# A change to a kernel

A Trainium2 kernel in raw Bass. Each change is traced through the code before it is run; then its result is given, and at the end why.

## The kernel

This version passes the check below. Parts that the changes do not touch are left out, as marked.

~~~python
import concourse.bass as bass
from concourse import mybir
from contextlib import ExitStack
def build(nc, a, out):
    fp32 = mybir.dt.float32
    bf16 = mybir.dt.bfloat16
    u32 = mybir.dt.uint32
    ALU = mybir.AluOpType
    ACT = mybir.ActivationFunctionType
    AX = mybir.AxisListType
    x_dram, wr_dram = a["L0_attn_x"], a["L0_ffn_Wr"]
    B, S, D = x_dram.shape
    P = 128
    T = B * S
    NT = T // P
    BT = S // P
# ... lines 17 to 24 left out
    H1, DH = 16, 8
    SC1 = float(DH) ** -0.5
# ... lines 27 to 29 left out
    GH = 4
    NG = B * H1 // GH
    KQ = 72
    KM = KQ + 3
    NSORT = NT + E1 - 1
    NEG = -1.0e30
    STEPS = []
    for qc in range(S // 512):
# ... lines 38 to 40 left out
    NSTEP = len(STEPS)
    UNITS = []
    for u in range(8):
        UNITS += [(u // 2, 1, 4 + 2 * (u % 2)), (u // 2, 1, 5 + 2 * (u % 2)), (2 * (u // 4), 2, u % 4)]
# ... lines 45 to 51 stand in the diff
    def gathered(n):
        m = sum(1 if STEPS[i % NSTEP][2] == STEPS[i % NSTEP][1] * P else 2 for i in range(OUT0 + 1, n))
        return min(NT, m)
    def units_before(n):
        return min(NG * NU, NU + 2 + 3 * n, AHEAD + 2 * n)
    ctx = ExitStack()
    with ctx:
# ... lines 59 to 65 left out
        NACC = 4
        acc_rows = nc.dram_tensor("acc_rows", [NACC * T, D], fp32, kind="Internal").ap()
        q_scr = nc.dram_tensor("q_scr", [B, 3, NG // B, DH, GH * S], bf16, kind="Internal").ap()
        k_scr = nc.dram_tensor("k_scr", [B, 3, NG // B, DH, GH * S], bf16, kind="Internal").ap()
        m_scr = nc.dram_tensor("m_scr", [NG, 3 * GH * BT, P], bf16, kind="Internal").ap()
        xs_rows = nc.dram_tensor("xs_rows", [NSORT * P, D], fp32, kind="Internal").ap()
        ys_rows = nc.dram_tensor("ys_rows", [NSORT * P, D], fp32, kind="Internal").ap()
# ... lines 73 to 76 left out
        qk_mem = sb("qk_mem", [P, 2, T])
        qT, kT = qk_mem[:, 0, :], qk_mem[:, 1, :]
# ... lines 79 to 94 left out
        logits = mem1[:, 0:S]
# ... lines 96 to 111 left out
        probs = mem1[:, S:3 * S].rearrange("p (a s) -> p a s", a=2)
        probsT = mem1[:, 3 * S:5 * S].rearrange("p (a s) -> p a s", a=2)
# ... lines 114 to 124 left out
        b2p = mem1[0:2, S:S + NP * D].rearrange("p (n d) -> p n d", d=D)
        xg = mem1[:, 5 * S:5 * S + NP * D].rearrange("p (n d) -> p n d", d=D)
# ... lines 127 to 132 left out
        accs = w1r_flat[:, 0:NACC * T].rearrange("p (a t d) -> p a t d", a=NACC, d=D)
        identb = sb("identb", [P, P], bf16)
        causal = sb("causal", [P, P], bf16)
        before = sb("before", [P, P], bf16)
# ... lines 137 to 156 left out
        latT = w1r_flat[0:2 * LAT, NACC * T:NACC * T + T]
        parts_mem = w2s_flat.bitcast(bf16)
        parts = [parts_mem[:, 3 * T * i:3 * T * i + 3 * T].rearrange("p (a t) -> p a t", a=3) for i in range(2)]
        stack_mem = w1r_flat.bitcast(bf16)
        SM = GH * S
        def stack(side, g):
            o = (2 * (g % 3) + side) * SM
            return stack_mem[:, o:o + SM].rearrange("p (j t) -> p j t", j=GH)
        pr1 = qk_mem[:, :, :].rearrange("p a t -> p (a t)").rearrange("p (r j t) -> p r j t", r=2, j=GH)
        v_ext = xnT[:, :].rearrange("p (a t j c) -> p a t j c", a=2, t=BT, j=GH)
# ... lines 167 to 175 left out
        negm = sb("negm", [P, GH, BT])
        negr = sb("negr", [P, GH, BT])
        mparts = sb("mparts", [P, 3, GH, BT], bf16)
        mrows = sb("mrows", [3 * GH * BT, P], bf16)
        rden = sb("rden", [P, 4, GH])
# ... lines 181 to 186 left out
        tile_c = hb[:, 0, 0:NSORT * E1].rearrange("p (j e) -> p j e", e=E1)
# ... lines 188 to 193 left out
        iota_j = sb("iota_j", [P, NSORT])
        tile_f = sb("tile_f", [P, NSORT])
        tile_e = sb("tile_e", [P, NSORT], mybir.dt.int32)
# ... lines 197 to 199 left out
        pS = pb("pS", [P, 2, S])
        pT = pb("pT", [P, 2, 512])
        pM = pb("pM", [P, 512])
        pH = pb("pH", [P, 512])
        names = ("s_const s_xrows s_zero s_ones "
                 "s_st s_mv s_ve s_sd s_rstd s_xn s_wload s_wrload s_bload s_b1load s_b2load s_w2load "
                 "s_wtr s_wt s_xtr s_xt s_vo0 s_vo0e s_lg s_lgc s_pj s_pje_a s_pje_v "
                 "s_S s_max s_nm s_exp s_tr s_ev s_pv s_ri s_fin "
                 "s_t1 s_t2 s_t3 s_tf s_hb s_sl s_we s_wn s_ctr s_cc s_so "
                 "s_k1 s_w1load s_b1load1 s_cload s_wall s_xs0 s_silu s_x1 s_af s_rt s_oh s_rk s_rkc "
                 "s_q1 s_q1e s_la s_lae s_kk s_kke s_vv s_v1e s_cp s_sub s_scr "
# ... lines 211 to 217 stand in the diff
        s_w1 = [sem(f"s_w1_{i}") for i in range(RING)]
        s_sc = [sem(f"s_sc{i}") for i in range(2)]
        s_stk = [sem(f"s_stk{i}") for i in range(3)]
        s_ysd = [sem(f"s_ysd{i}") for i in range(2)]
# ... lines 222 to 226 left out
        acc_t = acc_rows.rearrange("(a t p) d -> p a t d", p=P, a=NACC)
        w1_v = a["L0_ffn_W1"].rearrange("e s d m -> d (e s) m")
        w2_v = a["L0_ffn_W2"].rearrange("e s m k -> m (e s) k")
        def ffn_part(n):
            m = n - FFN0
            return (m // 3, m % 3) if 0 <= m < 3 * NSORT else (-1, -1)
        def sel_count(n):
            return sum(1 for m in range(n + 1) if STEPS[m % NSTEP][2] == STEPS[m % NSTEP][1] * P)
        def ends(n):
            if n < 0 or n >= NG * NSTEP:
                return -1
            qc, kt = STEPS[n % NSTEP][:2]
            return 2 * (n // NSTEP) + qc if kt == 4 * qc + 3 else -1
        def ffn_count(n):
            return min(max(n - FFN0, 0), 3 * NSORT)
        def wait_ffn(eng, m):
# ... lines 243 to 249 stand in the diff
                sp.dma_start(x_sb[:, 4 * c:4 * c + 4, :], x_t[:, 4 * c:4 * c + 4, :]).then_inc(s_x[c], 16)
            for j in range(4):
                w = a[("L0_attn_w_q", "L0_attn_w_k", "L0_attn_w_v", "L0_attn_w_out")[j]]
                sp.dma_start(w_in[:, j, :], w).then_inc(sm["s_wload"], 16)
# ... lines 254 to 283 left out
            sp.dma_start(xs_t[:, NT:NSORT, :], zer[:, 0:NSORT - NT, :]).then_inc(sm["s_xs0"], 16)
            for j in range(NACC):
                sp.dma_start(acc_t[:, j, :, :], zeros[:, :, :]).then_inc(sm["s_accz"], 16)
# ... lines 287 to 300 left out
            for p in range(RING, NP):
                sp.wait_ge(sm["s_h"], p - RING + 1)
# ... lines 303 to 305 left out
            sp.wait_ge(sm["s_h"], NP)
            for c in range(4):
                for j in range(NACC):
                    sp.dma_start(accs[:, j, 4 * c:4 * c + 4, :], acc_t[:, j, 4 * c:4 * c + 4, :]).then_inc(s_x[c], 16)
# ... lines 310 to 315 left out
            def load_stack(g):
                b, g4 = g // (NG // B), g % (NG // B)
                sp.wait_ge(sm["s_scr"], 16 * 6 * (b + 1))
                if g < 3:
                    sp.wait_ge(sm["s_vo"], g + 1)
                if g == 2:
                    sp.wait_ge(sm["s_vv"], NC)
# ... lines 323 to 341 stand in the diff
                sp.wait_ge(sm["s_mte"], g + 1)
                sp.dma_start(m_scr[g], mrows[:, :]).then_inc(sm["s_mscr"], 16)
                sp.wait_ge(sm["s_mscr"], 16 * (g + 1))
                sp.dma_start(stack(0, g)[KQ:KM, :, :].rearrange("p j t -> p (j t)"),
# ... lines 346 to 355 left out
            for n in range(NG * NSTEP + 2):
                g = (n + 4) // NSTEP
                if (n + 4) % NSTEP == 0 and g < NG:
                    store_m(g)
                if n % NSTEP == 0 and n // NSTEP + 2 < NG and n:
                    load_stack(n // NSTEP + 2)
                j, sub = ffn_part(n)
                if sub == 0 and j + 3 < NSORT:
# ... lines 364 to 366 left out
                if sub == 2:
                    sp.wait_ge(sm["s_fce"], j + 1)
                    sp.dma_start(ys_rows[j * P:j * P + P, :], ys_sb[:, j % 2, :]).then_inc(s_ysd[j % 2], 16)
            for c in range(4):
                sp.wait_ge(sm["s_fin2"], 2 * c + 2)
                sp.dma_start(out_t[:, 4 * c:4 * c + 4, :], x_sb[:, 4 * c:4 * c + 4, :]).then_inc(sm["s_out"], 16)
            for i in range(2):
                sp.wait_ge(s_ysd[i], 16 * ((NSORT + 1 - i) // 2))
# ... lines 375 to 377 left out
            sp.wait_ge(sm["s_accz"], 16 * NACC)
            sp.wait_ge(sm["s_out"], 64)
        @block.gpsimd
        def _(pool):
# ... lines 382 to 391 left out
            pool.iota(iota_j[:, :], [[1, NSORT]], base=0, channel_multiplier=0, allow_small_or_imprecise_dtypes=True).then_inc(sm["s_k1"], 1)
# ... lines 393 to 415 left out
            pool.wait_ge(sm["s_accz"], 16 * NACC)
            for p in range(NP):
                if p + 6 < NP:
                    gather(p + 6)
                pool.wait_ge(sm["s_ysc"], p + 1)
                if p >= 2:
                    pool.wait_ge(s_sc[p % 2], 16 * (p // 2))
                pool.indirect_dma_start(out=acc_rows,
                                        out_offset=bass.IndirectOffsetOnAxis(ap=s_idx[:, p:p + 1], axis=0),
                                        in_=y_sb[:, p % 4, :], in_offset=None,
                                        compute_op=ALU.add).then_inc(s_sc[p % 2], 16)
            def build_v(g):
                if g >= 2:
                    pool.wait_ge(sm["s_pv1"], NSTEP * (g - 1))
# ... lines 430 to 435 stand in the diff
            pool.wait_ge(sm["s_v1e"], NC)
            pool.wait_ge(sm["s_vv"], NC)
            pool.wait_ge(sm["s_vo"], 3)
            pool.memset(xnT[:, :], 0.0).then_inc(sm["s_vz"], 1)
            pool.wait_ge(sm["s_vz"], 1)
            pool.memset(v_ext[:, :, :, :, DH:DH + 1], 1.0).then_inc(sm["s_vz"], 1)
# ... lines 442 to 451 left out
            for n in range(NG * NSTEP + 2):
                if n < NG * NSTEP:
                    qc, kt, q0, cols = STEPS[n % NSTEP]
                    if q0 == kt * P:
                        pool.wait_ge(sm["s_e1"], GH * n + GH)
                        blk_ = pr1[:, n % 2, :, 0:P]
                        pool.affine_select(out=blk_, in_=blk_, compare_op=ALU.is_ge, fill=0.0, base=0,
                                           pattern=[[0, GH], [1, P]], channel_multiplier=-1).then_inc(sm["s_sel"], 1)
                for t in range(2 * n + 2, 2 * n + 4) if 2 * n + 2 < NT else ():
                    sort_tile(t)
                if n % NSTEP == NSTEP - 3 and 2 <= n // NSTEP + 1 < NG:
                    build_v(n // NSTEP + 1)
                if n == OUT0 + 1:
                    for i in range(2):
                        pool.wait_ge(s_ysd[i], 16 * ((NSORT + 1 - i) // 2))
# ... lines 467 to 470 left out
        def _(pe):
# ... lines 472 to 529 left out
            def scores(i):
# ... lines 531 to 537 left out
                for h in range(2):
                    last = nc.tensor.matmul(pS[:, i % 2, h * 512:h * 512 + 512], qT[:, i * P:i * P + P],
                                            kT[:, b * S + h * 512:b * S + h * 512 + 512], start=True, stop=True)
# ... lines 541 to 577 left out
            def spread(p):
                pe.wait_ge(s_g[p % 4], 16 * (p // 4 + 1))
                if p >= 2:
                    pe.wait_ge(sm["s_xge"], p - 1)
                nc.tensor.transpose(pT[:, p % 2, 0:P], xg[:, p, :], ident[:, :]).then_inc(sm["s_xgt"], 1)
            def up(p):
                pe.wait_ge(sm["s_xge"], p + 1)
                pe.wait_ge(s_w1[p % RING], 16 * (p // RING + 1))
                if p >= 2:
                    pe.wait_ge(sm["s_hr"], p - 1)
# ... lines 588 to 590 left out
                last.then_inc(sm["s_h"], 1)
            def turn_h(p):
                pe.wait_ge(sm["s_hr"], p + 1)
                if p >= 2:
                    pe.wait_ge(sm["s_hbias"], p - 1)
                for s in range(NS):
                    last = nc.tensor.transpose(pS[:, p % 2, 512 + P * s:512 + P * s + P], hb[:, p % 2, P * s:P * s + P], ident[:, :])
                last.then_inc(sm["s_ht"], 1)
            def down(p):
                pe.wait_ge(sm["s_gelu"], p + 1)
# ... lines 601 to 605 left out
                if p >= 2:
                    pe.wait_ge(sm["s_ysc"], p - 1)
# ... lines 608 to 615 left out
                last.then_inc(sm["s_y"], 1)
# ... lines 617 to 629 left out
            pe.wait_ge(sm["s_ysc"], NP - 1)
# ... lines 631 to 643 left out
            def make_qk(b):
                for c in (2 * b, 2 * b + 1):
                    pe.wait_ge(sm["s_xt"], NC + c + 1)
                    if b:
                        pe.wait_ge(sm["s_q1e"], c - 1)
# ... lines 649 to 653 left out
                for c in (2 * b, 2 * b + 1):
                    if b:
                        pe.wait_ge(sm["s_kke"], c - 1)
# ... lines 657 to 673 left out
            pe.wait_ge(sm["s_q1e"], NC)
# ... lines 675 to 685 left out
            def unit(u):
                g = u // NU
                j, heads, qt = UNITS[u % NU]
                if u % NU == 0:
                    stack_ready(pe, g)
                if u == 0:
                    pe.wait_ge(sm["s_kke"], NC)
                    pe.wait_ge(sm["s_rt"], 1)
                if u >= 2:
                    pe.wait_ge(sm["s_um"], u - 1)
                keys = (qt + 1) * P
                if heads == 2:
                    spans = [(j, 0, 0, keys), (j + 1, 512, 0, keys)]
                else:
                    spans = [(j, 0, 0, 512), (j, 512, 512, keys - 512)]
                for h, at, k0, w in spans:
                    diag = heads == 2 or k0
                    last = nc.tensor.matmul(pS[:, u % 2, at:at + w], stack(0, g)[0:KQ, h, qt * P:qt * P + P],
                                            stack(1, g)[0:KQ, h, k0:k0 + w], start=True, stop=not diag)
                    if diag:
                        last = nc.tensor.matmul(pS[:, u % 2, at + w - P:at + w], identb[:, :], causal[:, :],
                                                start=False, stop=True)
                last.then_inc(sm["s_u"], 1)
            def turn_m(g):
                pe.wait_ge(sm["s_msp"], 5 * g + 5)
                nc.tensor.transpose(pH[:, :].bitcast(bf16)[0:3 * GH * BT, 0:P],
                                    mparts[:, :, :, :].rearrange("p a j t -> p (a j t)"), identb[:, :]).then_inc(sm["s_mt"], 1)
            def score(n, j):
                e = GH * n + j
# ... lines 715 to 718 left out
                if n == SPREAD0:
                    pe.wait_ge(sm["s_um"], NG * NU)
                elif n > SPREAD0:
                    pe.wait_ge(sm["s_e1"], e - GH + 1)
# ... lines 723 to 725 left out
                nc.tensor.matmul(bank, stack(1, g)[0:KM, j, kt * P:kt * P + P],
                                 stack(0, g)[0:KM, j, q0:q0 + cols], start=True, stop=True).then_inc(sm["s_s1"], 1)
            def weigh(n):
                g = n // NSTEP
                qc, kt, q0, cols = STEPS[n % NSTEP]
                pe.wait_ge(sm["s_e1"], GH * n + GH)
# ... lines 732 to 737 left out
                for j in range(GH):
# ... lines 739 to 742 left out
            def turn_acc(r):
                pe.wait_ge(sm["s_ace"], r + 1)
                for t in range(4):
                    last = nc.tensor.transpose(pM[:, t * P:t * P + P], acc_sb[:, r % 2, t * P:t * P + P], ident[:, :])
                last.then_inc(sm["s_tr1"], 1)
            def ffn(j, sub):
                if sub == 0:
# ... lines 750 to 753 left out
                elif sub == 1:
# ... lines 755 to 765 left out
                    last.then_inc(sm["s_fc"], 1)
            def turn_heads(c):
                pe.wait_ge(sm["s_nrm"], NG * (c // 2 + 1) - 1 + c % 2)
                if c:
# ... lines 770 to 775 stand in the diff
            def project1(c):
                pe.wait_ge(sm["s_ote"], c + 1)
                for t in range(4):
                    last = nc.tensor.matmul(pH[:, t * P:t * P + P], hs[:, c % 2, t * P:t * P + P], wo1[:, :],
                                            start=True, stop=True)
                last.then_inc(sm["s_pj1"], 1)
            for u in range(NU):
                unit(u)
# ... lines 784 to 786 left out
            for u in range(NU, units_before(0)):
                unit(u)
            pe.wait_ge(sm["s_rkc"], 1)
            for n in range(NG * NSTEP + 2):
                last_step = n >= NG * NSTEP
                units = range(units_before(n), units_before(n + 1))
                if not last_step:
                    score(n, 0)
                for u in units[:1]:
# ... lines 796 to 805 stand in the diff
                    if ffn_count(n):
                        wait_ffn(pe, ffn_count(n))
                    turn_m((n + 4) // NSTEP)
                if not last_step:
                    score(n, 3)
                if 1 <= n <= NG * NSTEP:
                    weigh(n - 1)
                j, sub = ffn_part(n)
                if sub >= 0:
                    pe.wait_ge(sm["s_mte"], min(NG, 1 + (n + 4) // NSTEP))
                    ffn(j, sub)
# ... lines 817 to 824 left out
        def _(dve):
            def ln_var(turn_, tiles, first=None):
# ... lines 827 to 830 left out
                if first is not None:
                    dve.wait_ge(sm["s_mv"], turn_ * NT + n1)
                    nc.vector.tensor_scalar(var_e[:, first:n1], mv[:, first:n1, 1], EPS, None, ALU.add).then_inc(sm["s_ve"], 1)
            def ln_rstd(k, n0, n1):
# ... lines 835 to 842 left out
                nc.vector.tensor_scalar(nw_, nw_, -0.5, 1.5, ALU.mult, ALU.add).then_inc(sm["s_rstd"], 1)
# ... lines 844 to 846 left out
            def ln_apply(tiles, src, dst):
                for t in tiles:
                    nc.vector.tensor_scalar(dst[:, t, :], src[:, t, :], mv[:, t, 0:1], rstd[:, t:t + 1],
                                            ALU.subtract, ALU.mult).then_inc(sm["s_xn"], 1)
            def route_a(dve):
# ... lines 852 to 854 left out
                wide = amax[:, :].unsqueeze(2).to_broadcast([P, NT, E1])
# ... lines 856 to 858 left out
                em = em8[:, :].unsqueeze(1).to_broadcast([P, NT, E1])
# ... lines 860 to 863 left out
                em_w = emin[:, :].unsqueeze(2).to_broadcast([P, NT, E1])
# ... lines 865 to 869 left out
            def route_b(dve):
# ... lines 871 to 877 left out
                src = rank[:, 1, :, :]
                for k in range(4):
                    sh, dst = 1 << k, cum[:, k % 2, :, :]
                    step(nc.vector.tensor_copy(dst[:, 0:sh, :], src[:, 0:sh, :]))
                    step(nc.vector.tensor_tensor(dst[:, sh:NT, :], src[:, sh:NT, :], src[:, 0:NT - sh, :], ALU.add))
                    src = dst
                count = src[:, NT - 1, :].unsqueeze(2).to_broadcast([P, E1, NT])
                step(nc.vector.tensor_tensor(full[:, :, :], count, m128[:, :].unsqueeze(1).to_broadcast([P, E1, NT]), ALU.is_gt))
                step(nc.vector.tensor_reduce(ctile[:, 0, :], full[:, :, :], AX.X, ALU.add))
                step(nc.vector.tensor_copy(ctile[:, 1, :], ctile[:, 0, :]))
                for e in range(1, E1):
                    step(nc.vector.tensor_tensor(ctile[:, 1, e:e + 1], ctile[:, 1, e:e + 1], ctile[:, 1, e - 1:e], ALU.add))
                step(nc.vector.tensor_tensor(ctile[:, 2, :], ctile[:, 1, :], ctile[:, 0, :], ALU.subtract))
                base = ctile[:, 2, :].unsqueeze(1).to_broadcast([P, NT, E1])
                step(nc.vector.tensor_tensor(cand[:, :, :], src, rank[:, 1, :, :], ALU.subtract))
                step(nc.vector.scalar_tensor_tensor(cand[:, :, :], base, float(P), cand[:, :, :], ALU.mult, ALU.add))
                nc.vector.tensor_tensor(tile_c[:, :, :], ctile[:, 1, :].unsqueeze(1).to_broadcast([P, NSORT, E1]),
                                        iota_j[:, :].unsqueeze(2).to_broadcast([P, NSORT, E1]), ALU.is_le).then_inc(sm["s_te"], 1)
                dve.wait_ge(sm["s_te"], 1)
                nc.vector.tensor_reduce(tile_f[:, :], tile_c[:, :, :], AX.X, ALU.add).then_inc(sm["s_te"], 1)
# ... lines 898 to 900 left out
                nc.vector.tensor_tensor(cand[:, :, :], cand[:, :, :], rank[:, 0, :, :], ALU.add).then_inc(sm["s_te"], 1)
# ... lines 902 to 904 left out
                nc.vector.tensor_reduce(pos_f[:, :], cand[:, :, :], AX.X, ALU.add).then_inc(sm["s_te"], 1)
# ... lines 906 to 908 left out
            nc.vector.memset(half_off[64:P, :], float(S)).then_inc(sm["s_ones"], 1)
# ... lines 910 to 913 left out
            for h in range(2):
                for c in (2 * h, 2 * h + 1):
                    dve.wait_ge(s_x[c], 16)
# ... lines 917 to 924 left out
            nc.vector.tensor_tensor(bvo[:, 0, :], pH[:, P:2 * P], bvo[:, 1, :], ALU.add).then_inc(sm["s_vo0e"], 1)
# ... lines 926 to 935 left out
            for dst_, src_ in ((brow_p, brow_qk[:, :]), (wqp, wq1[:, :]), (wkp, wku[:, 0:P])):
                nc.vector.tensor_copy(dst_[:, :].rearrange("p (g d j) -> p g d j", d=DH, j=GH),
                                      src_.rearrange("p (g j d) -> p g d j", d=DH, j=GH)).then_inc(sm["s_perm"], 1)
            def finish(i):
# ... lines 940 to 942 left out
                if i == 0:
                    dve.wait_ge(sm["s_accz"], 16 * NACC)
                    dve.wait_ge(sm["s_xs0"], 32)
                dve.wait_ge(sm["s_ri"], i + 1)
                nc.vector.scalar_tensor_tensor(s_sb[:, i, :], (pM, pH)[i % 2][:, 0:D], rinv[:, i:i + 1], bvo[:, 0, :],
                                               ALU.mult, ALU.add).then_inc(sm["s_fin"], 1)
# ... lines 949 to 953 left out
            def top_round(r):
# ... lines 955 to 958 left out
                r8 = slice(8 * r, 8 * r + 8)
# ... lines 960 to 963 left out
            def merge():
                dve.wait_ge(sm["s_t2"], CAP // 8)
                dve.wait_ge(sm["s_ones"], 6)
                nc.vector.tensor_scalar(top_f[:, :], top_i[:, :], half_off[:, 0:1], None, ALU.add).then_inc(sm["s_tf"], 1)
# ... lines 968 to 973 left out
                nc.vector.tensor_tensor(slot_d[:, :], lo_i, hi_i, ALU.subtract).then_inc(sm["s_sl"], 1)
# ... lines 975 to 978 left out
                for j in range(2):
                    nc.vector.tensor_tensor(slots[:, 2 + j, :], slot_d[:, :], hi_i, ALU.add).then_inc(sm["s_sl"], 1)
            def weights():
# ... lines 982 to 984 left out
                nc.vector.tensor_scalar(slots[:, 0:2, :], slot_m[:, :].unsqueeze(1).to_broadcast([E0, 2, CAP]),
                                        slot_s[:, 2:3], None, ALU.mult).then_inc(sm["s_sl"], 1)
            def columns():
                dve.wait_ge(sm["s_ctr"], 1)
                for h in range(2):
                    part = slice(64 * h, 64 * h + 64)
                    for k, dst_ in ((0, w_col), (1, i_col)):
                        src = pM[part, 256 + E0 * k:256 + E0 * k + E0].rearrange("p (n two) -> p n two", two=2)
                        nc.vector.tensor_copy(dst_[part, :], src[:, :, h]).then_inc(sm["s_cc"], 1)
                dve.wait_ge(sm["s_cc"], 4)
                nc.vector.tensor_copy(g_idx[:, :], i_col[:, :]).then_inc(sm["s_so"], 1)
                nc.vector.tensor_tensor(s_idx[:, :], i_col[:, :], s_off[:, :], ALU.add).then_inc(sm["s_so"], 1)
# ... lines 997 to 1010 left out
            def lift(p):
                dve.wait_ge(sm["s_xgt"], p + 1)
                if p >= 2:
                    dve.wait_ge(sm["s_h"], p - 1)
                nc.vector.tensor_copy(xgT[:, p % 2, :], pT[:, p % 2, 0:P]).then_inc(sm["s_xge"], 1)
            def scale_y(p):
                dve.wait_ge(sm["s_y"], p + 1)
                if p >= 4:
                    dve.wait_ge(s_sc[p % 2], 16 * (p // 2 - 1))
                nc.vector.tensor_scalar(y_sb[:, p % 4, :], (pM, pH)[p % 2][:, 0:D], w_col[:, p:p + 1], None,
                                        ALU.mult).then_inc(sm["s_ysc"], 1)
            lift(0)
            def bias_h(p):
                dve.wait_ge(sm["s_ht"], p + 1)
                if p >= 2:
                    dve.wait_ge(sm["s_y"], p - 1)
                nc.vector.tensor_tensor(hg[:, p % 2, :].rearrange("p (e s c) -> p e s c", e=2, s=NS),
                                        pS[:, p % 2, 512:1024].rearrange("p (s e c) -> p e s c", s=NS, e=2),
                                        b1T[:, 2 * NS * p:2 * NS * (p + 1)].rearrange("p (e s) -> p e s", e=2)
                                        .unsqueeze(3).to_broadcast([P, 2, NS, 64]), ALU.add).then_inc(sm["s_hbias"], 1)
# ... lines 1031 to 1035 left out
                if p >= 2:
                    scale_y(p - 2)
            bias_h(NP - 1)
            scale_y(NP - 2)
# ... lines 1040 to 1046 stand in the diff
                    dve.wait_ge(sm["s_sum"], 2 * c + 1)
                    nc.vector.tensor_tensor(accs[:, 0, t4, :], accs[:, 0, t4, :], accs[:, 1, t4, :], ALU.add).then_inc(sm["s_sum"], 1)
                for c in (2 * b, 2 * b + 1):
                    t4 = slice(4 * c, 4 * c + 4)
                    dve.wait_ge(sm["s_silu"], c + 1)
                    nc.vector.tensor_tensor(s_sb[:, t4, :], s_sb[:, t4, :], accs[:, 1, t4, :], ALU.mult).then_inc(sm["s_x1"], 1)
                    dve.wait_ge(sm["s_x1"], 2 * c + 1)
                    nc.vector.tensor_tensor(x_sb[:, t4, :], x_sb[:, t4, :], s_sb[:, t4, :], ALU.add).then_inc(sm["s_x1"], 1)
                    dve.wait_ge(sm["s_x1"], 2 * c + 2)
                    for t in range(4 * c, 4 * c + 4):
                        nc.vector.bn_stats(stats[:, t, :], x_sb[:, t, :]).then_inc(sm["s_st"], 1)
                ln_var(1, range(b * BT, b * BT + BT), b * BT)
            def experts_stats(b):
                for t in range(b * BT, b * BT + BT):
# ... lines 1061 to 1086 stand in the diff
            ln_rstd(4, 0, NT)
            nc.vector.scalar_tensor_tensor(nbias[:, :], mv[:, :, 0], -1.0, rstd[:, :], ALU.mult, ALU.mult).then_inc(sm["s_lnb"], 1)
            def unit(u):
                g = u // NU
                j, heads, qt = UNITS[u % NU]
                dve.wait_ge(sm["s_u"], u + 1)
                if u % NU == 0 and g:
                    dve.wait_ge(sm["s_msp"], 5 * g)
                keys = (qt + 1) * P
                if heads == 2:
                    nc.vector.tensor_reduce(negm[:, j:j + 2, qt],
                                            pS[:, u % 2, :].rearrange("p (a k) -> p a k", a=2)[:, :, 0:keys],
                                            AX.X, ALU.max, negate=True).then_inc(sm["s_um"], 1)
                else:
                    nc.vector.tensor_reduce(negm[:, j, qt:qt + 1], pS[:, u % 2, 0:keys],
                                            AX.X, ALU.max, negate=True).then_inc(sm["s_um"], 1)
                if u % NU == NU - 1:
                    split_m(g)
            def split_m(g):
# ... lines 1106 to 1110 left out
                nc.vector.tensor_tensor(negr[:, :, :], negm[:, :, :], mparts[:, 0, :, :], ALU.subtract).then_inc(sm["s_msp"], 1)
# ... lines 1112 to 1114 left out
                nc.vector.tensor_tensor(negr[:, :, :], negr[:, :, :], mparts[:, 1, :, :], ALU.subtract).then_inc(sm["s_msp"], 1)
                dve.wait_ge(sm["s_msp"], 5 * g + 4)
                nc.vector.tensor_copy(mparts[:, 2, :, :], negr[:, :, :]).then_inc(sm["s_msp"], 1)
            def rows_m(g):
# ... lines 1119 to 1121 left out
                nc.vector.tensor_copy(mrows[:, :], pH[:, :].bitcast(bf16)[0:3 * GH * BT, 0:P]).then_inc(sm["s_mte"], 1)
# ... lines 1123 to 1137 left out
            def add_bias(c):
                dve.wait_ge(sm["s_pj1"], c + 1)
                if c == 0:
                    dve.wait_ge(sm["s_fc"], NSORT)
                nc.vector.tensor_tensor(s_fin[:, 4 * c:4 * c + 4, :], pH[:, :].rearrange("p (t d) -> p t d", d=D),
                                        brow1[:, 1:2, :].to_broadcast([P, 4, D]), ALU.add).then_inc(sm["s_fin1"], 1)
            def weigh_experts(c):
                if c == 0:
                    dve.wait_ge(sm["s_al"], 1)
                    nc.vector.tensor_scalar(alpha[:, 1, :], alpha[:, 0, :], 1.0, None, ALU.add).then_inc(sm["s_als"], 1)
# ... lines 1148 to 1151 left out
                for t in range(4 * c, 4 * c + 4):
                    nc.vector.scalar_tensor_tensor(f_sb[:, t, :], f_sb[:, t, :], alpha[:, 2, t:t + 1], xn[:, t, :],
                                                   ALU.mult, ALU.add).then_inc(sm["s_als"], 1)
            def normalise(r):
                g, qc = r // 2, r % 2
                b, g4 = g // (NG // B), g % (NG // B)
                dve.wait_ge(sm["s_tr1"], r + 1)
                acc = pM[:, :].rearrange("p (t j c) -> p t j c", t=4, j=GH)
                nc.vector.reciprocal(rden[:, :, :], acc[:, :, :, DH]).then_inc(sm["s_rd1"], 1)
                dve.wait_ge(sm["s_rd1"], r + 1)
                t0 = b * BT + 4 * qc
                o = o_sb[:, t0:t0 + 4, g4 * GH * DH:(g4 + 1) * GH * DH].rearrange("p t (j d) -> p t j d", d=DH)
                nc.vector.tensor_tensor(o, acc[:, :, :, 0:DH], rden[:, :, :].unsqueeze(3).to_broadcast([P, 4, GH, DH]),
                                        ALU.mult).then_inc(sm["s_nrm"], 1)
            for u in range(NU):
                unit(u)
# ... lines 1168 to 1171 left out
            for u in range(NU, units_before(0)):
                unit(u)
            route_b(dve)
            dve.wait_ge(sm["s_scr"], 16 * 12)
            for n in range(NG * NSTEP + 2):
                j, sub = ffn_part(n - 1)
                if sub == 1:
# ... lines 1179 to 1181 left out
                    nc.vector.tensor_tensor(hs[:, j % 2, :].rearrange("p (c t) -> p c t", c=FC),
                                            pH[:, :].rearrange("p (c t) -> p c t", c=FC),
                                            s_tile[:, j % 2, 0:FC].unsqueeze(2).to_broadcast([P, FC, P]),
                                            ALU.add).then_inc(sm["s_fbe"], 1)
                if sub == 2:
                    dve.wait_ge(sm["s_fc"], j + 1)
                    if j >= 2:
                        dve.wait_ge(s_ysd[j % 2], 16 * (j // 2))
                    nc.vector.tensor_tensor(ys_sb[:, j % 2, :], pH[:, 0:D], b2_tile[:, j % 2, :],
                                            ALU.add).then_inc(sm["s_fce"], 1)
# ... lines 1192 to 1201 stand in the diff
                    fetch_w(0)
# ... lines 1203 to 1209 stand in the diff
                        weigh_experts(c)
            weigh_experts(NC - 1)
            def combine(c):
                t4 = slice(4 * c, 4 * c + 4)
                dve.wait_ge(sm["s_gate"], c + 1)
                dve.wait_ge(sm["s_fin1"], c + 1)
                nc.vector.tensor_tensor(s_fin[:, t4, :], s_fin[:, t4, :], f_sb[:, t4, :], ALU.mult).then_inc(sm["s_fin2"], 1)
                dve.wait_ge(sm["s_fin2"], 2 * c + 1)
                nc.vector.tensor_tensor(x_sb[:, t4, :], x_sb[:, t4, :], s_fin[:, t4, :], ALU.add).then_inc(sm["s_fin2"], 1)
# ... lines 1219 to 1224 left out
        def _(act):
            def first_tokens_out(c):
                act.wait_ge(sm["s_xtr"], c + 1)
                nc.scalar.copy(xnT[:, c * 512:c * 512 + 512], pT[:, (c + 1) % 2, :]).then_inc(sm["s_xt"], 1)
# ... lines 1229 to 1232 left out
            nc.scalar.copy(w_T[:, :, :].rearrange("p a b -> p (a b)"), pT[:, 0, :]).then_inc(sm["s_wt"], 1)
# ... lines 1234 to 1237 left out
            nc.scalar.copy(wr_T[:, 0:E0], pM[:, 0:E0]).then_inc(sm["s_wt"], 1)
            nc.scalar.copy(bvT[:, :], pM[:, 320:448]).then_inc(sm["s_wt"], 1)
            nc.scalar.copy(b1T[:, :], pM[:, 64:64 + E0 * NS]).then_inc(sm["s_wt"], 1)
            nc.scalar.copy(cenT[:, :], pM[:, 256:256 + E1]).then_inc(sm["s_wt"], 1)
            nc.scalar.copy(smallT[:, :], pM[:, 272:272 + 6 * E1]).then_inc(sm["s_wt"], 1)
# ... lines 1243 to 1258 left out
            for i in range(NT):
                exps(i)
                for h in range(2):
# ... lines 1262 to 1264 left out
                    nc.scalar.copy(probsT[:, i % 2, h * 512:h * 512 + 512], pT[:, h, :]).then_inc(sm["s_ev"], 1)
# ... lines 1266 to 1269 left out
            def gelu_h(p):
                act.wait_ge(sm["s_hbias"], p + 1)
                nc.scalar.activation(hg[:, p % 2, :], hg[:, p % 2, :], ACT.Gelu).then_inc(sm["s_gelu"], 1)
            for p in range(NP):
                act.wait_ge(sm["s_h"], p + 1)
                if p >= 2:
                    act.wait_ge(sm["s_ht"], p - 1)
                nc.scalar.copy(hb[:, p % 2, :], pS[:, p % 2, 0:512]).then_inc(sm["s_hr"], 1)
                if p:
                    gelu_h(p - 1)
            gelu_h(NP - 1)
# ... lines 1281 to 1287 stand in the diff
                nc.scalar.activation(sdev[:, bt], var_e[:, bt], ACT.Sqrt).then_inc(sm["s_sd"], 1)
            def tokens_out(b):
                for c in (2 * b, 2 * b + 1):
                    act.wait_ge(sm["s_xtr"], NC + c + 1)
                    nc.scalar.copy(xnT[:, c * 512:c * 512 + 512], pT[:, c % 2, :]).then_inc(sm["s_xt"], 1)
            def q_out(b):
                for c in (2 * b, 2 * b + 1):
                    act.wait_ge(sm["s_q1"], c + 1)
                    nc.scalar.activation(qT[:, c * 512:c * 512 + 512], pS[:, 0, (c % 2) * 512:(c % 2) * 512 + 512],
                                         ACT.Identity, bias=bcol1[:, 0:1]).then_inc(sm["s_q1e"], 1)
# ... lines 1298 to 1302 left out
            def k_out(b):
                for c in (2 * b, 2 * b + 1):
                    act.wait_ge(sm["s_kk"], c + 1)
                    nc.scalar.activation(kT[:, c * 512:c * 512 + 512], pS[:, 1, (c % 2) * 512:(c % 2) * 512 + 512],
                                         ACT.Identity, bias=bcol1[:, 1:2]).then_inc(sm["s_kke"], 1)
            def v_out(b):
                for c in (2 * b, 2 * b + 1):
# ... lines 1310 to 1324 stand in the diff
            nc.scalar.copy(bcol1[:, :], pM[:, 0:2]).then_inc(sm["s_bte"], 1)
            nc.scalar.copy(bvT[:, :], pM[:, P:2 * P]).then_inc(sm["s_bte"], 1)
            act.wait_ge(sm["s_bte"], 2)
# ... lines 1328 to 1345 stand in the diff
            for t in range(NT):
                if t == 0:
                    act.wait_ge(sm["s_x1"], 8)
                nc.scalar.activation(s_sb[:, t, :], xn[:, t, :], ACT.Identity, bias=nbias[:, t:t + 1],
# ... lines 1350 to 1352 left out
            def exps2(n, a):
                qc, kt, q0, cols = STEPS[n % NSTEP]
                act.wait_ge(sm["s_s1"], GH * n + 2 * a + 2)
# ... lines 1356 to 1359 left out
            def exps1(n, j):
                qc, kt, q0, cols = STEPS[n % NSTEP]
                act.wait_ge(sm["s_s1"], GH * n + j + 1)
# ... lines 1363 to 1365 left out
            def move_heads(c):
                act.wait_ge(sm["s_ot"], c + 1)
                nc.scalar.copy(hs[:, c % 2, :], pH[:, :]).then_inc(sm["s_ote"], 1)
            for n in range(NG * NSTEP + 2):
# ... lines 1370 to 1372 left out
                elif n < NG * NSTEP:
                    exps2(n, 0)
                j, sub = ffn_part(n - 1)
                if sub == 0:
# ... lines 1377 to 1382 left out
                if sub == 1:
# ... lines 1384 to 1391 left out
                elif n < NG * NSTEP:
                    exps2(n, 1)
                r = ends(n - 1)
                if r >= 0:
# ... lines 1396 to 1398 left out
                    nc.scalar.copy(acc_sb[:, r % 2, :], pM[:, :]).then_inc(sm["s_ace"], 1)
            def gate(c):
                t4 = slice(4 * c, 4 * c + 4)
                act.wait_ge(sm["s_als"], 2 + 4 * c + 4)
                nc.scalar.activation(f_sb[:, t4, :], f_sb[:, t4, :], ACT.Silu).then_inc(sm["s_gate"], 1)
# ... lines 1404 to 1428 left out
~~~

## The check

Each version is built for the chip and then run in the instruction-level simulator with its race detector on. The run must end, and the outputs must be finite and agree with the reference within bounds. A version can fail by a data race, a semaphore race, a deadlock, NaN or inf, wrong values, a read of memory that it has not written, or a refusal by the build. The simulator fills memory that was never written with NaN and refuses most reads of bytes that still belong to an earlier tile.

## Change 1, to the kernel above

~~~diff
--- before.py
+++ after.py
@@ -45,7 +45,7 @@
     NU = len(UNITS)
     SLOT_STEP = 12
     AHEAD = NU + 8
-    FFN0 = 12
+    FFN0 = 11
     OUT0 = FFN0 + 3 * NSORT + 1
     OUTS = [OUT0, OUT0 + 3, NG * NSTEP - 6]
     SPREAD0 = (NG * NU - AHEAD) // 2
@@ -211,7 +211,7 @@
                  "s_u s_um s_msp s_mt s_mte s_mrow s_s1 s_e1 s_sel s_pv1 s_ace s_tr1 s_rd1 s_nrm s_ve_b "
                  "s_pos s_te s_wj s_fa s_fae s_fb s_fbe s_relu s_fc s_fce s_al s_als s_gate "
                  "s_fin2 s_perm s_btr s_bte s_mscr s_ot s_ote s_pj1 s_fin1 s_vz s_vo s_smw s_lnb "
-                 "s_xgt s_xge s_h s_hr s_ht s_hbias s_gelu s_y s_ysc s_accz s_sum s_out").split()
+                 "s_xgt s_xge s_h s_hr s_ht s_hbias s_gelu s_y s_ysc s_accz s_sum s_sum2 s_out").split()
         sm = {n: sem(n) for n in names}
         s_x = [sem(f"s_xin{c}") for c in range(4)]
         s_g = [sem(f"s_gat{i}") for i in range(4)]
@@ -243,7 +243,7 @@
             j, sub = (m - 1) // 3, (m - 1) % 3
             eng.wait_ge(sm[("s_fae", "s_fbe", "s_fce")[sub]], j + 1)
         def stack_ready(eng, g):
-            eng.wait_ge(s_stk[g % 3], 16 * 18 * (g // 3 + 1))
+            eng.wait_ge(s_stk[g % 3], 16 * 6 * (g // 3 + 1))
         @block.sync
         def _(sp):
             for c in range(4):
@@ -323,19 +323,15 @@
                 if g >= 3:
                     sp.wait_ge(sm["s_s1"], GH * NSTEP * (g - 2))
                 for x in range(3):
-                    for y in range(3):
-                        r = 24 * x + 8 * y
-                        for side in range(2):
-                            src = (q_scr[b, x, g4], k_scr[b, y, g4])[side]
-                            sp.dma_start(stack(side, g)[r:r + DH, :, :].rearrange("p j t -> p (j t)"),
-                                         src).then_inc(s_stk[g % 3], 16)
+                    rows = slice(3 * DH * x, 3 * DH * x + 3 * DH)
+                    for side in range(2):
+                        part = (q_scr[b, x, g4].unsqueeze(0).to_broadcast([3, DH, GH * S]), k_scr[b, :, g4])[side]
+                        sp.dma_start(stack(side, g)[rows, :, :].rearrange("p j t -> p (j t)"),
+                                     part).then_inc(s_stk[g % 3], 16)
             def store_parts(b):
-                for st in range(3):
-                    for side in range(2):
-                        if st < 2:
-                            sp.wait_ge(sm["s_cp"], 4 * b + 2 * st + side + 1)
-                        else:
-                            sp.wait_ge(sm["s_sub"], 4 * b + 2 + side + 1)
+                for side in range(2):
+                    for st in range(3):
+                        sp.wait_ge(sm["s_cp" if st < 2 else "s_sub"], 4 * b + 2 * side + min(st, 1) + 1)
                         sp.dma_start((q_scr, k_scr)[side][b, st].rearrange("g d (j t) -> (g d j) t", j=GH),
                                      parts[side][:, st, b * S:b * S + S]).then_inc(sm["s_scr"], 16)
             def store_m(g):
@@ -430,6 +426,12 @@
                 b, g4 = g // (NG // B), g % (NG // B)
                 src = v_sb[:, b * BT:b * BT + BT, g4 * GH * DH:(g4 + 1) * GH * DH].rearrange("p t (j d) -> p t j d", d=DH)
                 pool.tensor_copy(v_ext[:, g % 2, :, :, 0:DH], src).then_inc(sm["s_ve_b"], 1)
+            for c in (2, 3):
+                t4 = slice(4 * c, 4 * c + 4)
+                pool.wait_ge(s_x[c], 16 + 16 * NACC)
+                pool.tensor_tensor(accs[:, 0:2, t4, :], accs[:, 0:2, t4, :], accs[:, 2:4, t4, :], ALU.add).then_inc(sm["s_sum2"], 1)
+                pool.wait_ge(sm["s_sum2"], 2 * (c - 2) + 1)
+                pool.tensor_tensor(accs[:, 0, t4, :], accs[:, 0, t4, :], accs[:, 1, t4, :], ALU.add).then_inc(sm["s_sum2"], 1)
             pool.wait_ge(sm["s_x1"], 8)
             for g in range(3):
                 pool.memset(stack(1, g)[64:KM, :, :], 1.0).then_inc(sm["s_vo"], 1)
@@ -770,6 +772,7 @@
                     pe.wait_ge(sm["s_fin1"], c)
                 else:
                     pe.wait_ge(sm["s_fce"], NSORT)
+                    pe.wait_ge(sm["s_mte"], NG)
                 for t in range(4):
                     last = nc.tensor.transpose(pH[:, t * P:t * P + P], o_sb[:, 4 * c + t, :], ident[:, :])
                 last.then_inc(sm["s_ot"], 1)
@@ -796,10 +799,10 @@
                     unit(u)
                 if not last_step:
                     score(n, 1)
+                if n >= 2 and ends(n - 2) >= 0:
+                    turn_acc(ends(n - 2))
                 for u in units[1:]:
                     unit(u)
-                if n >= 2 and ends(n - 2) >= 0:
-                    turn_acc(ends(n - 2))
                 if not last_step:
                     score(n, 2)
                 if (n + 4) % NSTEP == 0 and (n + 4) // NSTEP < NG:
@@ -1040,7 +1043,7 @@
             scale_y(NP - 1)
             dve.wait_ge(sm["s_xrows"], 64)
             def join_layers(b):
-                for c in (2 * b, 2 * b + 1):
+                for c in (0, 1) if b == 0 else ():
                     t4 = slice(4 * c, 4 * c + 4)
                     dve.wait_ge(s_x[c], 16 + 16 * NACC)
                     nc.vector.tensor_tensor(accs[:, 0:2, t4, :], accs[:, 0:2, t4, :], accs[:, 2:4, t4, :], ALU.add).then_inc(sm["s_sum"], 1)
@@ -1061,26 +1064,27 @@
                     dve.wait_ge(sm["s_xn"], NT + t + 1)
                     nc.vector.bn_stats(stats[:, t, :], xn[:, t, :]).then_inc(sm["s_st"], 1)
                 ln_var(2, range(b * BT, b * BT + BT), 0 if b == B - 1 else None)
-            def take_parts(b):
+            def take_parts(b, side):
                 bs = slice(b * S, b * S + S)
                 for st in range(2):
-                    for side in range(2):
-                        dve.wait_ge(sm["s_cp"], 4 * b + 2 * st + side + 1)
-                        rest = qk_mem[:, side, bs]
-                        nc.vector.tensor_tensor(parts[side][:, 2, bs] if st else rest, rest, parts[side][:, st, bs],
-                                                ALU.subtract).then_inc(sm["s_sub"], 1)
+                    dve.wait_ge(sm["s_cp"], 4 * b + 2 * side + st + 1)
+                    rest = qk_mem[:, side, bs]
+                    nc.vector.tensor_tensor(parts[side][:, 2, bs] if st else rest, rest, parts[side][:, st, bs],
+                                            ALU.subtract).then_inc(sm["s_sub"], 1)
             join_layers(0)
             ln_rstd(2, 0, BT)
             ln_apply(range(BT), x_sb, xn)
             dve.wait_ge(sm["s_btr"], 2)
             nc.vector.tensor_tensor(brow1[:, 1, :], brow1[:, 1, :], pH[:, 0:P], ALU.add).then_inc(sm["s_bte"], 1)
             join_layers(1)
+            take_parts(0, 0)
             ln_rstd(3, BT, NT)
             ln_apply(range(BT, NT), x_sb, xn)
+            take_parts(0, 1)
             experts_stats(0)
-            take_parts(0)
             experts_stats(1)
-            take_parts(1)
+            take_parts(1, 0)
+            take_parts(1, 1)
             dve.wait_ge(sm["s_af"], 1)
             nc.vector.tensor_copy(aff[:, :, :].rearrange("p t e -> p (t e)"), pS[:, 0, 0:NT * E1]).then_inc(sm["s_rt"], 1)
             route_a(dve)
@@ -1192,10 +1196,13 @@
                 for c, first in enumerate(OUTS):
                     if n == first + 2:
                         add_bias(c)
-                for u in range(units_before(n), units_before(n + 1)):
+                units = range(units_before(n), units_before(n + 1))
+                for u in units[:1]:
                     unit(u)
                 if n >= 2 and ends(n - 2) >= 0:
                     normalise(ends(n - 2))
+                for u in units[1:]:
+                    unit(u)
                 if (n + 4) % NSTEP == 0 and (n + 4) // NSTEP < NG:
                     rows_m((n + 4) // NSTEP)
                 if n == FFN0 - 2:
@@ -1203,7 +1210,7 @@
                 if n == FFN0 - 1:
                     fetch_w(1)
                 j, sub = ffn_part(n)
-                if sub == 1 and 1 <= j and j + 1 < NSORT:
+                if sub == 0 and 1 <= j and j + 1 < NSORT:
                     fetch_w(j + 1)
                 for c in range(NC - 1):
                     if n == NG * NSTEP - 6 + 2 * c:
@@ -1281,7 +1288,7 @@
             def silus(b):
                 for c in (2 * b, 2 * b + 1):
                     t4 = slice(4 * c, 4 * c + 4)
-                    act.wait_ge(sm["s_sum"], 2 * c + 2)
+                    act.wait_ge(sm[("s_sum", "s_sum2")[b]], 2 * (c % 2) + 2)
                     nc.scalar.activation(accs[:, 1, t4, :], accs[:, 0, t4, :], ACT.Silu).then_inc(sm["s_silu"], 1)
             def roots(k, bt):
                 act.wait_ge(sm["s_ve"], k + 1)
@@ -1310,15 +1317,13 @@
                     act.wait_ge(sm["s_vv"], c + 1)
                     nc.scalar.copy(v_sb[:, 4 * c:4 * c + 4, :],
                                    (pM, pH)[c % 2][:, :].rearrange("p (t d) -> p t d", d=D)).then_inc(sm["s_v1e"], 1)
-            def part(b, st):
+            def part(b, side, st):
                 if st == 0:
-                    act.wait_ge(sm["s_q1e"], 2 * b + 2)
-                    act.wait_ge(sm["s_kke"], 2 * b + 2)
+                    act.wait_ge(sm[("s_q1e", "s_kke")[side]], 2 * b + 2)
+                else:
+                    act.wait_ge(sm["s_sub"], 4 * b + 2 * side + 1)
                 bs = slice(b * S, b * S + S)
-                for side in range(2):
-                    if st:
-                        act.wait_ge(sm["s_sub"], 4 * b + 2 * (st - 1) + side + 1)
-                    nc.scalar.copy(parts[side][:, st, bs], qk_mem[:, side, bs]).then_inc(sm["s_cp"], 1)
+                nc.scalar.copy(parts[side][:, st, bs], qk_mem[:, side, bs]).then_inc(sm["s_cp"], 1)
             silus(0)
             roots(2, slice(0, BT))
             act.wait_ge(sm["s_btr"], 1)
@@ -1328,18 +1333,22 @@
             tokens_out(0)
             silus(1)
             q_out(0)
+            part(0, 0, 0)
             latents(0)
+            part(0, 0, 1)
             roots(3, slice(BT, NT))
             k_out(0)
-            part(0, 0)
+            part(0, 1, 0)
             tokens_out(1)
-            part(0, 1)
+            part(0, 1, 1)
             v_out(0)
             q_out(1)
+            part(1, 0, 0)
             latents(1)
+            part(1, 0, 1)
             k_out(1)
-            for st in range(2):
-                part(1, st)
+            part(1, 1, 0)
+            part(1, 1, 1)
             v_out(1)
             roots(4, slice(0, NT))
             act.wait_ge(sm["s_lnb"], 1)
~~~

### Trace

1. Hunks in order.
 - `FFN0` 12 to 11: moves `OUT0`, `OUTS`, `ffn_part`, `ffn_count`, the fetches and the gathers.
 - `names`: adds `s_sum2`.
 - `stack_ready`: 18 becomes 6 increments of 16 on `s_stk`.
 - `load_stack`: six DMAs per group, q broadcast three times, k as `k_scr[b, :, g4]`.
 - `store_parts`: side outer, new counts on `s_cp`/`s_sub`.
 - gpsimd: sums for `accs` c = 2, 3, on `s_x`, `s_sum2`.
 - `turn_heads(0)`: added wait on `s_mte`.
 - PE: `turn_acc` before `units[1:]`.
 - DVE: `join_layers(1)` without sums; `take_parts(b, side)` moved and split; `normalise` between units; `fetch_w(j+1)` at sub 0.
 - ACT: `silus` wait; `part(b, side, st)` split and interleaved.

2. Constants. S = 1024 gives STEPS of 4 + 8 = 12, NG = 8, 96 steps, NU = 24, AHEAD = 32. E1 is not printed. With E1 = 8 as an example, NSORT = 23, the last ffn step is n = 11 + 68 = 79, OUT0 = 81, OUTS = [81, 84, 90].

3. Does `pH` stay exclusive after the shift? `turn_m` runs at n = 8, 20, 32, ..., 80. At n = 20, `ffn_count` is 9, so `wait_ffn` takes m-1 = 8: j = 2, sub = 2, `s_fce` >= 3. That is the evacuation DVE performs at the top of iteration 20, for PE's ffn at 19. Then PE's `ffn(3, 0)` waits `s_mte` >= 1 + 24//12 = 3, which `rows_m(2)` supplies in DVE iteration 20. Each `turn_m` is 12 apart, so the phase is always sub 2. At n = 80 the count is 69 and `s_fce` >= 23. First trip n = 11 waits `s_mte` >= 2, met at n = 8. In the example `turn_heads(0)` comes at 81, one step after `turn_m(7)`, and no ffn wait remains between them. The new `pe.wait_ge(sm["s_mte"], NG)` closes that access. `rows_m(7)` is in DVE iteration 80 and needs nothing from PE's 81, so there is no cycle.

4. Output side. `turn_heads(1)` at 84 waits `s_fin1` >= 1 from `add_bias(0)` at DVE 83. `s_nrm` 7 and 8 are long met; c = 2 needs 15, r = 14 ends at step 87 and is normalised at 89, before 90. Gathers start at 82: steps 82 to 87 give one each, 88 to 91 two each, 92 and 93 one each: 16. They wait on all `s_ysd`. What `f_sb` aliases is left out, so that is not judged.

5. Fetch at sub 0. With `ffn_part(n)` = (j, 0), DVE writes slot (j+1)%2, last used by j-1. Earlier in the same DVE iteration, sub == 2 for n-1 waits `s_fc` >= j, so the matmuls of j-1 are over, and the add that reads `b2_tile` has been issued on DVE. The `s_tile` read was one step earlier. The first case, j = 1, refills slot 0 after j = 0. The inside of `fetch_w` is left out; no printed reader is overtaken.

6. Stack contents. Old rows 24x+8y held q part x and k part y. The new q source is `[8, 4096]` broadcast to `[3, 8, 4096]`: rows 24x+8y+d hold q part x, row d. `k_scr[b, :, g4]` is `[3, 8, 4096]`: rows 24x+8y+d hold k part y. These are identical. Increments: 3 × 2 = 6 per group, 96. For g = 0 the wait is 96, for g = 3 it is 192, for g = 6 it is 288. These are full totals, as the Trainium skill's DMA page requires ("only the full 16" per DMA).

7. Is the DMA legal? The destination is a 2-dim `[24, 4096]` and the source is 3-dim with the same 98304 elements. The destination as written steps partitions only in dim 0, so it is not the later-dim partition step that the DMA page warns of, unless the builder reshapes it. The source may repeat by that page. Whether the builder accepts unequal ranks is not shown; it remains a residual risk. Descriptor counts are far below 65,535: 24 rows of 8 KiB.

8. Part counts. ACT increments `s_cp` in the order (0,0,0), (0,0,1), (0,1,0), (0,1,1), then b = 1: the value after (b, side, st) is 4b + 2·side + st + 1. DVE's `s_sub` has the same formula. `store_parts(0)` side 1: waits `s_cp` 3, `s_cp` 4, `s_sub` 4. Part 2 is written at st = 1, `s_sub` 4b+2·side+2. b = 1, side 1 gives 7, 8, 8. All agree.

9. Handoff in `qk_mem`. ACT copies, `s_cp` 1; DVE subtracts in place, `s_sub` 1; ACT st 1 waits `s_sub` 1, copies, `s_cp` 2; DVE waits 2, subtracts to `parts[.][:, 2]`. DVE's own read-after-write is ordered through ACT. The ACT page of side 0 now needs only `s_q1e`, side 1 only `s_kke`; each names the writer of its own half.

10. Can the interleaving deadlock? DVE: `join_layers(1)`, `take_parts(0,0)`, `ln_rstd(3)`, `ln_apply`, `take_parts(0,1)`. ACT: `silus(1)`, `q_out(0)`, `part(0,0,0)`, `latents(0)`, `part(0,0,1)`, `roots(3)`, `k_out(0)`, `part(0,1,0)`, `tokens_out(1)`, `part(0,1,1)`. `take_parts(0,0)` needs q and latents of b = 0. In the passing order ACT already finished `latents(0)` before `roots(3)`, and DVE could not pass `ln_rstd(3)` without it, so that PE work needs nothing from beyond. `roots(3)` needs `s_ve` from `join_layers(1)`, which precedes. `tokens_out(1)` needs `xn` of b = 1, applied before `take_parts(0,1)`. `take_parts(1,0)` stands after the stats, and `part(1,0,0)` needs `v_out(0)` and `q_out(1)`, for whose inputs DVE has already issued everything. No cycle.

11. GpSimd sums. All operands are fp32 SBUF slices, no PSUM. `s_x[c]` >= 80 = 16 + 4·16 covers the loads. Counts: c = 2 increments to 1, waits 1, increments to 2; c = 3 to 3, waits 3, to 4. The wait honours the GPSIMD page's warning on consecutive Pool instructions. `silus(1)` waits 2 and 4; `silus(0)` waits `s_sum` 2 and 4. DVE then waits `s_silu` 3 and 4 before reading `accs[:, 1]`.

12. `accs` against stacks: `accs` is 32 KiB of `w1r_flat`, stack slots 0 to 3 of 8 KiB. Stack memsets wait `s_x1` >= 8, which follows sums, Silu and products; stack loads wait `s_vo`. Closed. `latT` at 32 to 40 KiB is slot 4, guarded by `s_vv` for g = 2.

13. `turn_acc` move. At step n PE does unit first, `turn_acc`, remaining units; DVE does unit first, `normalise`, remaining units: the same order. `s_ace` comes from ACT iteration n-1, whose last exponentials need `score(n-1, 3)`, already issued. A later `weigh(n-1)` still follows. `units[1]` waits `s_um` for unit u-2, already reduced. `turn_acc` touches `pM` only; units touch `pS`. No cycle.

14. Weighing. All printed counts, orders and aliases close. The riskiest new access is the stack load, ordered by `eng.wait_ge(s_stk[g % 3], 16 * 6 * (g // 3 + 1))`; its unequal ranks are the one refusal that could appear. Next is `pH` at OUT0, closed by the `s_mte` wait. The forecast is a pass.

Verdict before the run: it passes the check (chance of passing: 80 in 100).

### Result

The version passed the check.

## Why change 1 passed

A near version failed with a data race:

~~~text
PsumBankConflict: PSUM bank conflict (core 0): PE WRITE(pH) and the earlier DVE READ(pH) both use PSUM bank 7, partitions 0-31, and nothing orders them: the earlier instruction is DVE instruction #796 and engine PE is only synchronized with DVE instructions through #795.
Prior Instruction I-7145 : DVE TensorCopy wait:S[s_mscr]>=112 out=[dt.bfloat16@mrows_set:[[128, 96], [1, 128]]] in=[dt.bfloat16@pH_set:[[1024, 96], [1, 128]]]  update:S[s_mte]++1
[cut]
~~~

From that version to this one (the hunks that bear on the fault; 10 others are left out):

~~~diff
--- before.py
+++ after.py
@@ -771,4 +773,5 @@
                 else:
                     pe.wait_ge(sm["s_fce"], NSORT)
+                    pe.wait_ge(sm["s_mte"], NG)
                 for t in range(4):
                     last = nc.tensor.transpose(pH[:, t * P:t * P + P], o_sb[:, 4 * c + t, :], ident[:, :])
~~~

The tightest place is `pH` at the join of the expert pipeline and output projection. The rule, from the PSUM skill page and the message, is that PE must not write a bank while an unordered DVE read of it in the same 32-partition quadrant may run.

E1 is unprinted; E1 = 8 gives NSORT = 23. With FFN0 = 12, the last `ffn` fell at n = 80 and waited `min(NG, 1 + (n + 4) // NSTEP)` = 8 on `s_mte`, so PE had passed `rows_m(7)`. With FFN0 = 11, the last is at 79 and waits only for 7. At 80 PE runs `turn_m(7)`, and DVE runs `rows_m(7)` after its last `s_fce` add. `turn_heads(0)`'s wait for `s_fce` >= NSORT therefore does not cover that copy. The added `pe.wait_ge(sm["s_mte"], NG)` does.

The near version lacks that line. Its FFN0 is not printed; it is inferred to be 11, because with 12 the last `ffn` wait would have ordered the copy. Its message names the DVE copy `pH` to `mrows` with `s_mscr` >= 112 = 16 × 7, hence g = 7, and a PE write to `pH`. PE knew DVE only through #795, likely the last `s_fce` add. The PE write is likely `turn_heads(0)`'s transpose; the message does not name it. On a chip such an overlap would be a bank collision (not run).

The trace in hindsight. Step 3 decided it: it found that after the shift "no ffn wait remains between them" and named the `s_mte` wait as the closure, exactly what the near version lacked.

The pass settles step 7's doubt: the builder takes the `[24, 4096]` destination with the `[3, 8, 4096]` source. The wait counts of steps 6, 8 and 11 also held in the run. Step 2 took E1 = 8 as an example; 112 = 16 × 7 fits g = 7 but does not prove E1. Step 5 rested on the unseen body of `fetch_w`, and step 10 partly on unprinted PE order. Step 14 ranked the stack load above `pH`; the near run shows `pH` was the place that broke.

To carry over. When a pipeline's start is moved by one step, recompute the last trip's wait values: a wait in its final stage may have been the only order between a PSUM bank's last read and the next phase's first write.
